# A change to a kernel

A Trainium2 kernel in raw Bass. Each change is traced through the code before it is run; then its result is given, and at the end why.

## The inputs

From the reference program:

~~~python
kernel_name = 'mk_gnn_resnorm_d4_gnn_r8_40c523'
~~~

The reference program's inputs, by name, type and shape:

~~~text
x: float32 [6250, 96]
src: int32 [106250]
dst: int32 [106250]
edge_attr_96: float32 [106250, 96]
edge_weight: float32 [106250]
L0_gnn_Wq: float32 [96, 96]
L0_gnn_bq: float32 [96]
L0_gnn_Wk: float32 [96, 96]
L0_gnn_bk: float32 [96]
L0_gnn_We: float32 [96, 96]
L0_gnn_be: float32 [96]
L0_gnn_Wv: float32 [96, 96]
L0_gnn_bv: float32 [96]
L1_gnn_W_self1: float32 [96, 96]
L1_gnn_W_neigh1: float32 [96, 96]
L1_gnn_W_pool: float32 [96, 96]
L1_gnn_b_pool: float32 [96]
L1_gnn_W_self2: float32 [96, 96]
L1_gnn_W_neigh2: float32 [96, 96]
L1_gnn_g1: float32 [96]
L1_gnn_beta1: float32 [96]
L1_gnn_g2: float32 [96]
L1_gnn_beta2: float32 [96]
L2_gnn_weight: float32 [96, 96]
L2_gnn_bias: float32 [96]
L3_gnn_W: float32 [96, 96]
L3_gnn_bias: float32 [96]
L3_gnn_gamma: float32 [96]
L3_gnn_beta: float32 [96]
~~~

## The kernel

This version passes the check below. Parts that the changes do not touch are left out, as marked.

~~~python
from contextlib import ExitStack
import concourse.bass as bass
from concourse import mybir
P = 128
TQ = 4
QE = TQ * P
GQ = 4
GP = GQ // 2
CT = 4
CN = CT * P
HEADS = 8
RJ = 8
PARTS = 3
# ... lines 14 to 20 left out
I32 = mybir.dt.int32
# ... lines 22 to 28 left out
def wait(eng, sem, value):
    if isinstance(value, int) and value <= 0:
        return
    if isinstance(sem, Signal):
        eng.wait_ge(sem.sem, value + sem.base)
    else:
        eng.wait_ge(sem, value)
# ... lines 36 to 39 left out
        self.sem, self.base = sem, base
class Steps:
    def __init__(self, eng, sem, pin):
        self.eng, self.sem, self.n, self.pin = eng, sem, 0, pin
    def did(self, ins):
        ins.then_inc(self.sem, 1)
        self.n += 1
    def settle(self):
        self.eng.wait_ge(self.sem, self.n)
def gnn_kernel(nc, N, E, dims, a):
    F = dims["F"]
    NT, QT, ET = node_tiles(N), q_tiles(N), edge_tiles(E)
    NP, NPQ, EP = NT * P, QT * P, ET * P
    NQ, NG = ET // TQ, ET // TQ // GQ
    NC = -(-NT // CT)
    QC = -(-QT // CT)
    RP = ET // RJ
    D = F // HEADS
    F1 = F + 1
    KV, PAIR = 2 * F, 2 * F
    SC = F + HEADS
    AGG = SC + 1
    ACC = NP + QE
    assert RP <= P and F % 32 == 0 and AGG <= P
# ... lines 64 to 70 stand in the diff
        left = N - min(N, (c + 1) * CN)
        return -(-(E - left) // QE) - 1
    TAIL = ready(0) // GQ
# ... lines 74 to 77 left out
    with ctx:
        def sb(name, shape, dt=F32):
            return ctx.enter_context(nc.sbuf_tensor(name, shape, dt))
        def sem(name):
            return ctx.enter_context(nc.semaphore(name))
        def sems(name, n):
            return [sem(f"{name}{m}") for m in range(n)]
        def dram(name, shape, dt=F32):
            return nc.dram_tensor(name, shape, dt, kind="Internal").ap()
        kv_table = dram("kv_table", (NPQ, KV))
        q_table = dram("q_table", (NPQ, PARTS * F), BF16)
        pair_table = dram("pair_table", (NP, PAIR))
        ci_table = dram("ci_table", (NP, F))
        h_table = dram("h_table", (NP, F))
        rank_rows = dram("rank_rows", (NQ, QE), BF16)
        keep_rows = dram("keep_rows", (NQ, QE), BF16)
        deg_row = dram("deg_row", (NT, P))
        ident = sb("ident", [P, P])
# ... lines 96 to 101 left out
        src_lo = sb("src_lo", [P, ET])
        src_hi = sb("src_hi", [P, ET])
# ... lines 104 to 107 left out
        part_max = sb("part_max", [P, 2])
# ... lines 109 to 123 stand in the diff
        w2_t = sb("w2_t", [F, F1])
        ib_t = sb("ib_t", [F, F1])
        row_one = sb("row_one", [F, F1])
        center = sb("center", [F, F])
        w3_c = sb("w3_c", [F, F])
# ... lines 129 to 134 left out
        bn_par = sb("bn_par", [F, 4])
        gamma = sb("gamma", [F1, F])
        beta = sb("beta", [P, F])
# ... lines 138 to 140 left out
        msg = sb("msg", [P, 2, TQ, AGG])
# ... lines 142 to 163 left out
        at = 0
# ... lines 165 to 168 left out
        attr = carve(GQ * QE)[0:F1].rearrange("f (k e) -> f k e", k=GQ)
# ... lines 170 to 172 left out
        at = 0
        keep_row = carve(GQ * QE // 2)[0:F].bitcast(BF16).rearrange("f (k e) -> f k e", k=GQ)
        scanned = carve(2 * QE)[0:F].rearrange("f (k e) -> f k e", k=2)
# ... lines 176 to 179 left out
        weight_col = src_hi
        x_cols = acc_max[0:F1, 0:NPQ]
# ... lines 182 to 192 stand in the diff
        keep_b = prep[2][0:RP, W // 2:W].bitcast(BF16)
# ... lines 194 to 200 stand in the diff
        gathered = acc_max[:, 4 * F + 2 * P:4 * F + 2 * P + 2 * CT * F].rearrange("p (b t f) -> p b t f", b=2, t=CT)
        bank = [ctx.enter_context(nc.psum_tensor(f"bank{n}", [P, 512], F32)) for n in range(8)]
# ... lines 203 to 205 left out
        beta_row = bank[7][:, 256:256 + F]
        def quad(b, w):
            return b[:, 0:TQ * w].rearrange("p (j f) -> p j f", j=TQ)
# ... lines 209 to 211 left out
        iota_over_hi = bank[7][:, 0:NT].rearrange("p (o e) -> p o e", o=1).to_broadcast([P, TQ, NT])
        made, made_col = sem("made"), sem("made_col")
        ready_v, ready_p = sem("ready_v"), sem("ready_p")
# ... lines 215 to 224 stand in the diff
        idx_in = sems("idx_in", GP)
        rows_in = sems("rows_in", GQ)
        attr_in, rank_in, keep_in = sems("attr_in", GP), sems("rank_in", GP), sems("keep_in", GP)
# ... lines 228 to 254 left out
        c_mm, c_leak, c_act, c_scale, c_table, c_outs = sem("c_mm"), sem("c_leak"), sem("c_act"), sem("c_scale"), sem("c_table"), sems("c_outs", 2)
        u_x, u_turned, u_cols, u_mm, u_done = (sem(f"u_{n}") for n in ("x", "turned", "cols", "mm", "done"))
# ... lines 257 to 263 stand in the diff
                if loop:
                    with eng.Fori(lo, hi) as i:
                        body(i, kind)
                else:
# ... lines 268 to 273 stand in the diff
        def side_tile(q, kind):
            return kind and (not isinstance(q, int) or q < NT)
        def static(q):
            return isinstance(q, int)
# ... lines 278 to 282 left out
        def load_idx(sp, g, h):
            sp.dma_start(src_idx[:, 2 * h:2 * h + 2, :], a["src_cols"][bass.ds(g * 2, 2)].rearrange("q p t -> p q t")).then_inc(idx_in[h], 16)
        def next_idx(sp, s, i, h):
            for k in (2 * h, 2 * h + 1):
                wait(sp, rows_in[k], s.rows + (i + 1) * 16 * TQ)
            sp.sem_inc(pin_sp, 1)
# ... lines 289 to 298 stand in the diff
                sp.dma_start(q_win[:, k, j, :], q_table[bass.ds(first[j], P), :]).then_inc(win_in[k], 16)
# ... lines 300 to 313 left out
        def _(sp):
# ... lines 315 to 372 stand in the diff
                for h in range(GP):
# ... lines 374 to 389 stand in the diff
            wait(sp, deg_copied, 1)
# ... lines 391 to 448 left out
        def _(pool):
            pool.memset(ident[:], 0.0).then_inc(made, 1)
            pool.wait_ge(made, 1)
            pool.affine_select(out=ident[:], in_=ident[:], compare_op=ALU.not_equal, fill=1.0, base=0,
                               pattern=[[-1, P]], channel_multiplier=1).then_inc(made, 1)
            pool.iota(iota_s[:], [[1, P]], base=0, channel_multiplier=0, allow_small_or_imprecise_dtypes=True).then_inc(made_col, 1)
# ... lines 455 to 466 stand in the diff
                wait(pool, relu_outs[b], 16 * len(range(b, NC, 2)))
# ... lines 468 to 471 left out
            for b in range(2):
                wait(pool, d_outs[b], 16 * len(range(b, NC, 2)))
# ... lines 474 to 482 stand in the diff
                pe.wait_ge(ready_v, 2 if c == 0 else 3)
                if c == 4:
# ... lines 485 to 510 stand in the diff
                return at
            def window(out, nrow, at, left, right):
                for j in range(TQ):
                    here = bass.ds(at[j], P) if j else slice(0, P)
                    mm = pe.matmul(out[0:nrow, here], left(j), right(j), start=(j == 0), stop=(j == TQ - 1), skip_group_check=True)
                return mm
            s0 = passes[0]
            def factors(q, i, k, js):
                if 0 in js:
                    wait(pe, attr_in[k // 2], (i + 1) * 16)
                    wait(pe, msg_done, q - 1)
# ... lines 522 to 528 stand in the diff
                if TQ - 1 in js:
                    mm.then_inc(q_done, 1)
            def aggregate0(q, k):
                at = offsets(q)
# ... lines 533 to 535 left out
                window(bank[4], AGG, at, lambda j: msg[:, k % 2, j, :], lambda j: same[:, k % 2, j, :]).then_inc(s0.agg_done.sem, 1)
            same0_ready = s0.same_done
# ... lines 538 to 543 stand in the diff
            def turn_x(c):
                wait(pe, a_x, c + 1)
                wait(pe, a_relu, c)
                for m, t in enumerate(tiles_of(c)):
                    tr = pe.transpose(bank[6][0:F, m * P:(m + 1) * P], x_nodes[:, t, :], ident[:])
                tr.then_inc(a_turned_x, 1)
# ... lines 550 to 560 stand in the diff
                    q = i * GQ + k
                    if not (static(q) and q == 0):
# ... lines 563 to 573 left out
                    if more:
# ... lines 575 to 581 stand in the diff
                    turn_sums(c)
# ... lines 583 to 594 left out
            def back(q, k):
                wait(pe, scan_done, q + 1)
                wait(pe, peak_done, q)
                if static(q):
# ... lines 599 to 605 stand in the diff
                wait(pe, s1.same_done, q + 1)
                wait(pe, s1.copied, q)
                window(bank[2], F, at, lambda j: rows[:, k, j, 0:F], lambda j: same[:, k % 2, j, :]).then_inc(s1.agg_done.sem, 1)
            def count(q, k):
                wait(pe, hot_done, q + 1)
                for j in range(TQ):
                    mm = pe.matmul(hist, hot_lo[:, k % 2, j, :], hot_hi[:, k % 2, j, :], start=(static(q) and q == 0 and j == 0),
# ... lines 613 to 620 left out
            def norm_parts(c):
                here = slice(c * CN, c * CN + len(tiles_of(c)) * P)
                n = len(tiles_of(c)) * P
# ... lines 624 to 632 stand in the diff
                    q = i * GQ + k
                    behind = not (static(q) and q == 0)
# ... lines 635 to 710 left out
            for c in ripe(NQ, 1):
                wait(pe, s3.copied, ready(c) + 1)
# ... lines 713 to 748 stand in the diff
                act.sem_inc(pin_act, 1)
                act.mul(part[0:nrow, k % 2:k % 2 + 1], dst[0:nrow, bass.ds(first, 1)], cont[0:nrow, bass.ds(q, 1)]).then_inc(counts(held), 1)
# ... lines 751 to 755 left out
                act.activation(dst[0:nrow, bass.ds(first, 1)], src[0:nrow, 0:1], ACT.Identity,
                               bias=part[0:nrow, k % 2:k % 2 + 1]).then_inc(counts(copied), 1)
# ... lines 758 to 765 stand in the diff
# ... lines 766 to 793 left out
            def first_pass(i, kind):
                for k in range(GQ):
# ... lines 796 to 799 left out
                    act.activation(msg[:, k % 2, :, F:SC], score[:], ACT.Exp).then_inc(exp_done, 1)
                    if not (static(q) and q == 0):
# ... lines 802 to 808 stand in the diff
# ... lines 809 to 918 left out
        def _(dve):
# ... lines 920 to 931 stand in the diff
                dve.tensor_tensor(rank_b.rearrange("p (j e) -> p j e", j=RJ), by_tile, by_tile[:, :, 0:1].to_broadcast([RP, RJ, P]),
                                  ALU.subtract).then_inc(ranked, 1)
                dve.tensor_tensor(keep_b, edge_i, prev_i, ALU.is_equal).then_inc(ranked, 1)
            def edge_columns():
                dve.wait_ge(s_cols, 48)
                st.did(dve.tensor_tensor(rank_last[:], rank_col[:].bitcast(I32), rank_last[:].bitcast(I32), ALU.not_equal))
                st.settle()
                st.did(dve.tensor_tensor(rank_col[:], rank_col[:].bitcast(I32), first_b, ALU.subtract))
                st.settle()
                st.did(dve.scalar_tensor_tensor(out=rank_last[:], in0=rank_col[:], scalar=1.0, in1=rank_last[:], op0=ALU.add, op1=ALU.mult))
                st.settle()
                st.did(dve.tensor_scalar(rank_last[:], rank_last[:], -1.0, None, ALU.add))
                dve.wait_ge(s_first, 16)
                dve.wait_ge(s_quads, 32)
                by_quad = starts[:].rearrange("o (q t) -> o q t", t=TQ)
                dve.tensor_tensor(offs[:].rearrange("o (q t) -> o q t", t=TQ), by_quad, by_quad[:, :, 0:1].to_broadcast([1, NQ, TQ]),
                                  ALU.subtract).then_inc(offs_done, 1)
                dve.tensor_tensor(cont[:], quad_i[:, 0, :], quad_i[:, 1, :], ALU.is_equal).then_inc(offs_done, 1)
# ... lines 950 to 956 stand in the diff
                dve.memset(ws2_t[:, F:F1], 0.0)
# ... lines 958 to 993 stand in the diff
# ... lines 994 to 1007 left out
            def norm_of(c, root, r, s):
# ... lines 1009 to 1012 left out
                if s is not None:
                    st.did(dve.scalar_tensor_tensor(out=s, in0=moments[:, c % 2, 0:n, 0], scalar=-1.0, in1=r, op0=ALU.mult, op1=ALU.mult))
                    st.settle()
            def nodes1(c):
# ... lines 1017 to 1022 stand in the diff
                st.settle()
                st.did(dve.reciprocal(z_inv[:, 0:n, :], z_inv[:, 0:n, :]))
# ... lines 1025 to 1038 left out
            def first_pass(i, kind):
                for k in range(GQ):
# ... lines 1041 to 1058 left out
                    dve.tensor_tensor(heads(msg[:, k % 2, :, 0:F]), heads(rows[:, k, :, F:KV]),
# ... lines 1060 to 1073 stand in the diff
                for c in ripe(slot, 1):
# ... lines 1075 to 1170 left out
            def nodes4(c):
# ... lines 1172 to 1174 left out
                for m, t in enumerate(tiles):
                    b = (bank[0], bank[1], bank[5], bank[6])[2 * (c % 2) + m // 2][:, (m % 2) * 2 * F:(m % 2 + 1) * 2 * F]
                    ins = dve.scalar_tensor_tensor(out=xu[:, t, :], in0=b, scalar=c_in[:, t:t + 1], in1=xu[:, t, :], op0=ALU.mult, op1=ALU.add)
# ... lines 1178 to 1209 left out
            def sum5(c):
# ... lines 1211 to 1213 left out
                for m, t in enumerate(tiles):
                    ins = dve.scalar_tensor_tensor(out=h_new[:, c % 2, m, :], in0=centred(c)[m][:, F:2 * F], scalar=r_all[:, t:t + 1],
# ... lines 1216 to 1256 left out
            dve.wait_ge(s_weight, 16)
# ... lines 1258 to 1267 stand in the diff
    src, dst = np.asarray(inputs["src"]), np.asarray(inputs["dst"])
    attr, weight = np.asarray(inputs["edge_attr_96"]), np.asarray(inputs["edge_weight"])
# ... lines 1270 to 1278 left out
    before = np.full((et * P,), -1, dst.dtype)
    before[1:] = dp[:-1]
    after = np.full((et * P,), -1, dst.dtype)
    after[:-1] = dp[1:]
    tiles = dp.reshape(et, P)
    return n, e, f, {
# ... lines 1285 to 1291 left out
        "quad_first": np.ascontiguousarray(tiles[::TQ, 0]).reshape(1, et // TQ),
        "quad_before": np.ascontiguousarray(before.reshape(et, P)[::TQ, 0]).reshape(1, et // TQ),
# ... lines 1294 to 1300 stand in the diff
    from concourse.bass_utils import run_bass_kernel_spmd as _run
# ... lines 1302 to 1310 left out
~~~

## The check

Each version is built for the chip and then run in the instruction-level simulator with its race detector on. The run must end, and the outputs must be finite and agree with the reference within bounds. A version can fail by a data race, a semaphore race, a deadlock, NaN or inf, wrong values, a read of memory that it has not written, or a refusal by the build. The simulator fills memory that was never written with NaN and refuses most reads of bytes that still belong to an earlier tile. The race detector takes semaphore waits and drains, with what follows from them, as order. Queue order serves between TensorE's matmuls and transposes, except in the row-tile case below; on another engine it does not order a compute instruction's write after an earlier compute instruction's read, whatever the distance. It also counts as data races, when nothing orders them, two engines on one PSUM bank and 32-partition quadrant, reads included; two matmuls from different row tiles of one tiling mode into one bank and quadrant; and two Pool instructions in which different Q7 cores both read or both write the same 16 partitions, the cores being counted from each operand's start partition. A wait on an engine's compute instruction covers its earlier compute instructions. Most reads of SBUF or PSUM bytes last written under another tensor's name are refused, padding included.

## Change 1, to the kernel above

~~~diff
--- before.py
+++ after.py
@@ -64,7 +64,7 @@
     def tiles_of(c, n=NT):
         return range(c * CT, min(n, (c + 1) * CT))
     def upper(c):
-        return sum(len(tiles_of(m, QT)) > 2 for m in range(c + 1))
+        return sum(len(tiles_of(m)) > 2 for m in range(c + 1))
     def valid(c):
         return min(N, (c + 1) * CN) - c * CN
     def ready(c):
@@ -109,15 +109,10 @@
         acc = sb("acc", [P, ACC])
         acc_max = sb("acc_max", [P, ACC])
         spare = sb("spare", [P, 2 * NP])
-        w_qkv = sb("w_qkv", [F1, 3 * F])
-        w_e = sb("w_e", [F1, F])
-        w_pool = sb("w_pool", [F1, F])
-        w_s1 = sb("w_s1", [F, F])
-        w_s2 = sb("w_s2", [F, F])
-        w_n1 = sb("w_n1", [F, F])
-        w_n2 = sb("w_n2", [F, F])
-        w_2 = sb("w_2", [F1, F])
-        w_3 = sb("w_3", [F, F])
+        weights = sb("weights", [F1, 11 * F])
+        w_q, w_e, w_pool, w_2 = (weights[:, m * F:(m + 1) * F] for m in (2, 3, 4, 5))
+        w_kv = weights[:, 0:2 * F]
+        w_s1, w_s2, w_n1, w_n2, w_3 = (weights[0:F, m * F:(m + 1) * F] for m in range(6, 11))
         ws1_t = sb("ws1_t", [F, F1])
         ws2_t = sb("ws2_t", [F, F1])
         wn1_t = sb("wn1_t", [F, F])
@@ -182,11 +177,15 @@
         x_turn = spare[0:F1, 0:NP]
         r_wide = spare[0:F, NP:2 * NP]
         xu = spare[:, 0:NT * 2 * F].rearrange("p (t w) -> p t w", t=NT)
-        q_all = spare[:, 0:QC * CT * PARTS * F // 2].bitcast(BF16).rearrange("p (c t w) -> p c t w", c=QC, t=CT)
-        at = QC * CT * PARTS * F // 2
+        at = NP
         W = RJ * P
         prep = [spare[:, at + m * W:at + (m + 1) * W] for m in range(3)]
         assert at + 3 * W + ET + 2 * NQ <= 2 * NP
+        QB = 4
+        q_words = CT * PARTS * F // 2
+        assert QB * q_words + 2 * CT * F <= 3 * W
+        q_all = spare[:, at:at + QB * q_words].bitcast(BF16).rearrange("p (b t w) -> p b t w", b=QB, t=CT)
+        q_full = spare[:, at + QB * q_words:at + QB * q_words + 2 * CT * F].rearrange("p (b t w) -> p b t w", b=2, t=CT)
         edge_i = prep[0][0:RP].bitcast(I32)
         prev_i = prep[1][0:RP].bitcast(I32)
         rank_b = prep[2][0:RP, 0:W // 2].bitcast(BF16)
@@ -194,7 +193,6 @@
         first_b = spare[:, at + 3 * W:at + 3 * W + ET].bitcast(I32)
         quad_i = spare[:, at + 3 * W + ET:at + 3 * W + ET + 2 * NQ].bitcast(I32).rearrange("p (m q) -> p m q", m=2)
         kv_out = acc[:, 0:3 * CT * KV].rearrange("p (b t w) -> p b t w", b=3, t=CT)
-        q_full = acc[:, 3 * CT * KV:3 * CT * KV + 2 * CT * F].rearrange("p (b t w) -> p b t w", b=2, t=CT)
         x_two = acc_max[:, 0:2 * F].rearrange("p (k f) -> p k f", k=2)
         x_two_t = acc_max[0:F1, 2 * F:2 * F + 2 * P].rearrange("f (k e) -> f k e", k=2)
         x_plus = acc_max[:, 2 * F + 2 * P:4 * F + 2 * P].rearrange("p (k f) -> p k f", k=2)
@@ -215,10 +213,11 @@
         pin_act, pin_dve, pin_sp, pin_pool = sem("pin_act"), sem("pin_dve"), sem("pin_sp"), sem("pin_pool")
         seq = sem("seq")
         x_in = sems("x_in", 5)
-        s_qkv, s_edges, s_first, s_cols, s_src, s_quads = (sem(f"s_{n}") for n in ("qkv", "edges", "first", "cols", "src", "quads"))
-        s_weights, s_nodes, s_weight = sem("s_weights"), sem("s_nodes"), sem("s_weight")
+        s_kv, s_edges, s_first, s_cols, s_src, s_quads = (sem(f"s_{n}") for n in ("kv", "edges", "first", "cols", "src", "quads"))
+        s_weights, s_rows, s_nodes, s_weight = sem("s_weights"), sem("s_rows"), sem("s_nodes"), sem("s_weight")
         kv_mm, kv_act, kv_dve, kv_outs = sem("kv_mm"), sem("kv_act"), sem("kv_dve"), sems("kv_outs", 3)
-        q_mm, q_scaled, q_rest, q_mid, q_split, q_out = (sem(f"q_{n}") for n in ("mm", "scaled", "rest", "mid", "split", "out"))
+        q_mm, q_scaled, q_rest, q_mid, q_split = (sem(f"q_{n}") for n in ("mm", "scaled", "rest", "mid", "split"))
+        q_outs = sems("q_outs", QB)
         ranked, rows_out, prep_done = sem("ranked"), sem("rows_out"), sem("prep_done")
         offs_done = sem("offs_done")
         turned_w, copied_w, prod_w, rhs_done = (sem(n) for n in ("turned_w", "copied_w", "prod_w", "rhs_done"))
@@ -257,7 +256,11 @@
         d_mm, d_sum, d_scale, d_table, d_outs = sem("d_mm"), sem("d_sum"), sem("d_scale"), sem("d_table"), sems("d_outs", 2)
         v_plus, v_done, ones_row = sem("v_plus"), sem("v_done"), sem("ones_row")
         e_mm, e_sum, e_scale, e_table, e_outs = sem("e_mm"), sem("e_sum"), sem("e_scale"), sem("e_table"), sems("e_outs", 2)
-        W_LOADS = 8 + 3 + 4 + 4
+        QUERIES = 6
+        PREP = 16
+        assert QC - QUERIES + 2 <= PREP - 4 and PREP % GQ == 0
+        def query(q):
+            return q + QUERIES if isinstance(q, int) and q + QUERIES < QC else None
         block = ctx.enter_context(nc.Block())
         def rolled(eng, body, parts):
             for lo, hi, loop, kind in parts:
@@ -268,6 +271,7 @@
                     for i in range(lo, hi):
                         body(i, kind)
         PLAIN = [(0, 1, False, True), (1, TAIL, True, True), (TAIL, NG, False, True)]
+        FIRST = [(0, PREP // GQ, False, True), (PREP // GQ, TAIL, True, True), (TAIL, NG, False, True)]
         SIDE = NT // GQ
         WITH_SIDE = [(0, 1, False, True), (1, SIDE, True, True), (SIDE, SIDE + 1, False, True),
                      (SIDE + 1, TAIL, True, False), (TAIL, NG, False, False)]
@@ -289,10 +293,19 @@
             load_idx(sp, h if static(i) and i == NG - 1 else i * GP + GP + h, h)
         def load_attr(sp, g, h):
             sp.dma_start(attr[0:F, 2 * h:2 * h + 2, :], a["attr_cols"][:, bass.ds(g * (2 * QE), 2 * QE)]).then_inc(attr_in[h], 16)
+        def load_rank(sp, g, h):
             sp.dma_start(rank_row[:, 2 * h:2 * h + 2, :], pair_row(rank_rows, g).to_broadcast([P, 2 * QE])).then_inc(rank_in[h], 16)
         def load_keep(sp, g, h):
             sp.dma_start(keep_row[:, 2 * h:2 * h + 2, :], pair_row(keep_rows, g).to_broadcast([F, 2 * QE])).then_inc(keep_in[h], 16)
+        def store_query(sp, c):
+            n = len(tiles_of(c, QT))
+            wait(sp, q_split, c + 1)
+            sp.dma_start(q_table.rearrange("(t p) w -> p t w", p=P)[:, c * CT:c * CT + n, :],
+                         q_all[:, c % QB, 0:n, :]).then_inc(q_outs[c % QB], 16)
         def load_windows(sp, q, k):
+            if static(q):
+                c = min(q, QC - 1)
+                wait(sp, q_outs[c % QB], (c // QB + 1) * 16)
             _, first = nc.values_load_multi_w_load_instructions(starts[0:1, bass.ds(q * TQ, TQ)], engines=[sp.engine],
                                                                 min_val=0, max_val=NPQ - P)
             for j in range(TQ):
@@ -315,58 +328,47 @@
             edges = (0, CN, 4 * CN, 7 * CN, 10 * CN, NPQ)
             def load_x(m):
                 sp.dma_start(x_cols[0:F, edges[m]:edges[m + 1]], a["x_cols"][:, edges[m]:edges[m + 1]]).then_inc(x_in[m], 16)
-            load_x(0)
-            for m, (w, b) in enumerate((("L0_gnn_Wq", "L0_gnn_bq"), ("L0_gnn_Wk", "L0_gnn_bk"),
-                                        ("L0_gnn_Wv", "L0_gnn_bv"))):
-                sp.dma_start(w_qkv[0:F, m * F:(m + 1) * F], a[w]).then_inc(s_qkv, 16)
-                sp.dma_start(w_qkv[F:F1, m * F:(m + 1) * F], a[b].rearrange("(o f) -> o f", o=1)).then_inc(s_qkv, 16)
-            for m in range(1, 5):
+            sp.dma_start(w_kv, a["weights"][:, 0:2 * F]).then_inc(s_kv, 16)
+            for m in range(5):
                 load_x(m)
             sp.dma_start(edge_i, a["dst_tiles"].rearrange("(p j) e -> p (j e)", j=RJ)).then_inc(s_edges, 16)
             sp.dma_start(prev_i, a["dst_before"].rearrange("(p j) e -> p (j e)", j=RJ)).then_inc(s_edges, 16)
             sp.dma_start(starts[:], a["tile_first"]).then_inc(s_first, 16)
+            sp.dma_start(weights[:, 2 * F:11 * F], a["weights"][:, 2 * F:11 * F]).then_inc(s_weights, 16)
             sp.dma_start(first_b, a["tile_first"].to_broadcast([P, ET])).then_inc(s_cols, 16)
             sp.dma_start(rank_col[:].bitcast(I32), a["dst_cols"]).then_inc(s_cols, 16)
             sp.dma_start(rank_last[:].bitcast(I32), a["dst_next"]).then_inc(s_cols, 16)
             sp.dma_start(quad_i[:, 0, :], a["quad_first"].to_broadcast([P, NQ])).then_inc(s_quads, 16)
             sp.dma_start(quad_i[:, 1, :], a["quad_before"].to_broadcast([P, NQ])).then_inc(s_quads, 16)
-            for c in range(QC):
+            sp.dma_start(beta[:], a["L3_gnn_beta"].rearrange("(o f) -> o f", o=1).to_broadcast([P, F])).then_inc(s_rows, 16)
+            load_idx(sp, 0, 0)
+            load_idx(sp, 1, 1)
+            for c in range(NC):
                 wait(sp, kv_act, c + 1)
                 wait(sp, kv_dve, upper(c))
-                n = len(tiles_of(c, QT))
+                n = len(tiles_of(c))
                 sp.dma_start(kv_table.rearrange("(t p) w -> p t w", p=P)[:, c * CT:c * CT + n, :],
                              kv_out[:, c % 3, 0:n, :]).then_inc(kv_outs[c % 3], 16)
-            load_idx(sp, 0, 0)
-            load_idx(sp, 1, 1)
-            wait(sp, ranked, 2)
-            sp.dma_start(rank_rows.rearrange("(p r) e -> p (r e)", p=RP), rank_b).then_inc(rows_out, 16)
-            sp.dma_start(keep_rows.rearrange("(p r) e -> p (r e)", p=RP), keep_b).then_inc(rows_out, 16)
-            for c in range(QC):
-                wait(sp, q_split, c + 1)
-                n = len(tiles_of(c, QT))
-                sp.dma_start(q_table.rearrange("(t p) w -> p t w", p=P)[:, c * CT:c * CT + n, :],
-                             q_all[:, c, 0:n, :]).then_inc(q_out, 16)
-            sp.dma_start(src_lo[:].bitcast(I32).rearrange("p (g t) -> p g t", t=TQ), a["src_cols"].rearrange("g p t -> p g t")).then_inc(s_src, 16)
-            for t, w, b in ((w_e, "L0_gnn_We", "L0_gnn_be"), (w_pool, "L1_gnn_W_pool", "L1_gnn_b_pool"),
-                            (w_2, "L2_gnn_weight", "L2_gnn_bias"), (w_s1, "L1_gnn_W_self1", None),
-                            (w_s2, "L1_gnn_W_self2", None), (w_n1, "L1_gnn_W_neigh1", None),
-                            (w_n2, "L1_gnn_W_neigh2", None), (w_3, "L3_gnn_W", None)):
-                sp.dma_start(t[0:F, :], a[w]).then_inc(s_weights, 16)
-                if b:
-                    sp.dma_start(t[F:F1, :], a[b].rearrange("(o f) -> o f", o=1)).then_inc(s_weights, 16)
-            for m, v in enumerate(("L1_gnn_g1", "L1_gnn_g2", "L1_gnn_beta1", "L1_gnn_beta2")):
-                sp.dma_start(bn_par[:, m:m + 1], a[v].rearrange("(f o) -> f o", o=1)).then_inc(s_weights, 16)
-            sp.dma_start(ib_t[:, F:F1], a["L3_gnn_bias"].rearrange("(f o) -> f o", o=1)).then_inc(s_weights, 16)
-            sp.dma_start(gamma[:], a["L3_gnn_gamma"].rearrange("(o f) -> o f", o=1).to_broadcast([F1, F])).then_inc(s_weights, 16)
-            sp.dma_start(beta[:], a["L3_gnn_beta"].rearrange("(o f) -> o f", o=1).to_broadcast([P, F])).then_inc(s_weights, 16)
-            sp.dma_start(rhs_u[F:F1, 0:F], a["L2_gnn_bias"].rearrange("(o f) -> o f", o=1)).then_inc(s_weights, 16)
+                if c == 5:
+                    wait(sp, ranked, 2)
+                    sp.dma_start(rank_rows.rearrange("(p r) e -> p (r e)", p=RP), rank_b).then_inc(rows_out, 16)
+                    sp.dma_start(keep_rows.rearrange("(p r) e -> p (r e)", p=RP), keep_b).then_inc(rows_out, 16)
+                if c == 8:
+                    wait(sp, ready_v, 5)
+                    for h in range(GP):
+                        load_attr(sp, h, h)
             sp.wait_ge(s_first, 16)
             sp.wait_ge(rows_out, 32)
-            sp.wait_ge(q_out, 16 * QC)
             for h in range(GP):
-                load_attr(sp, h, h)
-                for k in (2 * h, 2 * h + 1):
-                    load_windows(sp, k, k)
+                load_rank(sp, h, h)
+            for q in range(GQ):
+                store_query(sp, q)
+                load_windows(sp, q, q)
+            sp.dma_start(src_lo[:].bitcast(I32).rearrange("p (g t) -> p g t", t=TQ), a["src_cols"].rearrange("g p t -> p g t")).then_inc(s_src, 16)
+            sp.dma_start(bn_par[:], a["columns"]).then_inc(s_rows, 16)
+            sp.dma_start(ib_t[:, F:F1], a["L3_gnn_bias"].rearrange("(f o) -> f o", o=1)).then_inc(s_rows, 16)
+            sp.dma_start(gamma[:], a["L3_gnn_gamma"].rearrange("(o f) -> o f", o=1).to_broadcast([F1, F])).then_inc(s_rows, 16)
+            sp.dma_start(rhs_u[F:F1, 0:F], a["L2_gnn_bias"].rearrange("(o f) -> o f", o=1)).then_inc(s_rows, 16)
             sp.dma_start(x_nodes[:], a["x_nodes"]).then_inc(s_nodes, 16)
             s = passes[0]
             def first_pass(i, kind):
@@ -374,16 +376,21 @@
                     g = i * GP + h
                     next_idx(sp, s, i, h)
                     if not (static(i) and i == NG - 1):
+                        for k in (2 * h, 2 * h + 1):
+                            c = query(i * GQ + k if static(i) else i)
+                            if c is not None:
+                                store_query(sp, c)
                         wait(sp, q_done, g * 2 + 2)
                         sp.sem_inc(pin_sp, 1)
                         load_attr(sp, g + GP, h)
+                        load_rank(sp, g + GP, h)
                         for k in (2 * h, 2 * h + 1):
                             load_windows(sp, i * GQ + GQ + k, k)
                     if static(i):
                         for slot in (2 * g, 2 * g + 1):
                             for c in ripe(slot, 2):
                                 store_pair(sp, c)
-            rolled(sp, first_pass, PLAIN)
+            rolled(sp, first_pass, FIRST)
             for slot in (NQ, NQ + 1):
                 for c in ripe(slot, 2):
                     store_pair(sp, c)
@@ -455,12 +462,12 @@
             pool.iota(iota_col[:], [[0, 1]], base=0, channel_multiplier=1, allow_small_or_imprecise_dtypes=True).then_inc(made_col, 1)
             pool.wait_ge(made_col, 2)
             for n, (tile, value) in enumerate(((x_cols[F:F1, 4 * CN:NPQ], 1.0), (row_one[:], 0.0), (row_one[:, F:F1], 1.0),
-                                               (msg[:, :, :, SC:AGG], 1.0), (acc[:, 3 * CT * KV + 2 * CT * F:ACC], 0.0))):
+                                               (msg[:, :, :, SC:AGG], 1.0), (acc[:, 3 * CT * KV:ACC], 0.0), (x_turn[F:F1, :], 1.0))):
                 wait(pool, ready_p, n)
                 pool.memset(tile, value).then_inc(ready_p, 1)
-            pool.wait_ge(ready_p, 5)
+            pool.wait_ge(ready_p, 6)
             for b in range(3):
-                wait(pool, kv_outs[b], 16 * len(range(b, QC, 3)))
+                wait(pool, kv_outs[b], 16 * len(range(b, NC, 3)))
             edge_pass_pool(pool, passes[0], kv_table, KV, msg_done)
             for b in range(2):
                 wait(pool, x_outs[b], 16 * len(range(b, NC, 2)))
@@ -474,9 +481,8 @@
             edge_pass_pool(pool, passes[3], h_table, F, passes[3].agg_done)
         @block.tensor
         def _(pe):
-            pe.wait_ge(s_qkv, 16 * 6)
-            for c in range(QC):
-                mine = list(tiles_of(c, QT))
+            pe.wait_ge(s_kv, 16)
+            for c in range(NC):
                 for m, lo in enumerate((0, 1, 4, 7, 10)):
                     if c == lo:
                         pe.wait_ge(x_in[m], 16)
@@ -485,26 +491,33 @@
                     pe.wait_ge(ready_p, 1)
                 wait(pe, kv_act, c - 1)
                 wait(pe, kv_dve, upper(c - 2))
-                for m, t in enumerate(mine):
+                for m, t in enumerate(tiles_of(c)):
                     mm = pe.matmul(bank[2 * (c % 2) + m // 2][:, (m % 2) * KV:(m % 2 + 1) * KV], x_cols[:, t * P:(t + 1) * P],
-                                   w_qkv[:, F:3 * F], start=True, stop=True)
+                                   w_kv, start=True, stop=True)
                 mm.then_inc(kv_mm, 1)
+            pe.wait_ge(s_weights, 16)
+            def queries(c):
                 wait(pe, q_scaled, c - 1)
-                for m, t in enumerate(mine):
-                    mm = pe.matmul(bank[4 + c % 2][:, m * F:(m + 1) * F], x_cols[:, t * P:(t + 1) * P], w_qkv[:, 0:F], start=True, stop=True)
+                for m, t in enumerate(tiles_of(c, QT)):
+                    mm = pe.matmul(bank[5 + c % 2][:, m * F:(m + 1) * F], x_cols[:, t * P:(t + 1) * P], w_q, start=True, stop=True)
                 mm.then_inc(q_mm, 1)
-            pe.wait_ge(s_weights, 16 * W_LOADS)
-            pe.wait_ge(made, 2)
-            pe.wait_ge(prep_done, 1)
-            pe.wait_ge(kv_act, QC)
-            pe.wait_ge(kv_dve, upper(QC - 1))
-            for m, w in enumerate((w_s1, w_s2, w_n1)):
-                pe.transpose(bank[6][0:F, m * F:(m + 1) * F], w[:], ident[0:F, 0:F])
-            pe.transpose(bank[6][0:F, 3 * F:3 * F + F1], w_2[:], ident[0:F1, 0:F1])
-            pe.matmul(bank[3][0:F, 0:F], center[:], w_3[:], start=True, stop=True).then_inc(turned_w, 1)
-            pe.wait_ge(copied_w, 1)
-            pe.matmul(bank[6][0:F1, 0:F], w2_t[:], w3_c[:], start=True, stop=True)
-            pe.matmul(bank[6][0:F1, F:2 * F], ib_t[:], center[:], start=True, stop=True).then_inc(prod_w, 1)
+            for c in range(QUERIES):
+                queries(c)
+            pe.wait_ge(kv_act, NC)
+            pe.wait_ge(kv_dve, upper(NC - 1))
+            def turn_weights():
+                pe.wait_ge(made, 2)
+                pe.wait_ge(prep_done, 1)
+                pe.wait_ge(s_rows, 16 * 5)
+                pe.wait_ge(q_scaled, QC)
+                for m, w in enumerate((w_s1, w_s2, w_n1)):
+                    pe.transpose(bank[6][0:F, m * F:(m + 1) * F], w, ident[0:F, 0:F])
+                pe.transpose(bank[6][0:F, 3 * F:3 * F + F1], w_2, ident[0:F1, 0:F1])
+                pe.matmul(bank[5][0:F, 0:F], center[:], w_3, start=True, stop=True).then_inc(turned_w, 1)
+            def fold_weights():
+                pe.wait_ge(copied_w, 1)
+                pe.matmul(bank[6][0:F1, 0:F], w2_t[:], w3_c[:], start=True, stop=True)
+                pe.matmul(bank[6][0:F1, F:2 * F], ib_t[:], center[:], start=True, stop=True).then_inc(prod_w, 1)
             def offsets(q):
                 _, at = nc.values_load_multi_w_load_instructions(offs[0:1, bass.ds(q * TQ, TQ)], engines=[pe.engine],
                                                                  min_val=0, max_val=QE - P)
@@ -522,7 +535,7 @@
                     wait(pe, pick_done, q + 1)
                     wait(pe, win_in[k], (i + 1) * 16 * TQ)
                 for j in js:
-                    pe.matmul(quad(bank[k % 2], F)[:, j, :], attr[:, k, j * P:(j + 1) * P], w_e[:], start=True, stop=True)
+                    pe.matmul(quad(bank[k % 2], F)[:, j, :], attr[:, k, j * P:(j + 1) * P], w_e, start=True, stop=True)
                     for m in range(PARTS):
                         mm = pe.matmul(quad(bank[2 + k % 2], F)[:, j, :], pick[:, k % 2, j * P:(j + 1) * P],
                                        q_win[:, k, j, m * F:(m + 1) * F], start=(m == 0), stop=(m == PARTS - 1))
@@ -538,6 +551,7 @@
             def turn_sums(c):
                 wait(pe, s0.copied, ready(c) + 1)
                 wait(pe, a_sum, c)
+                pe.wait_ge(rhs_done, 1)
                 for m, t in enumerate(tiles_of(c)):
                     tr = pe.transpose(bank[5][:, m * AGG:(m + 1) * AGG], acc[0:AGG, t * P:(t + 1) * P], ident[0:AGG, 0:AGG])
                 tr.then_inc(a_turned, 1)
@@ -550,11 +564,10 @@
             def pool_x(c):
                 wait(pe, a_cols, c + 1)
                 for m, t in enumerate(tiles_of(c)):
-                    mm = pe.matmul(bank[6][:, m * F:(m + 1) * F], x_turn[:, t * P:(t + 1) * P], w_pool[:], start=True, stop=True)
+                    mm = pe.matmul(bank[6][:, m * F:(m + 1) * F], x_turn[:, t * P:(t + 1) * P], w_pool, start=True, stop=True)
                 mm.then_inc(a_pool, 1)
             pe.wait_ge(offs_done, 2)
-            pe.wait_ge(rhs_done, 1)
-            pe.wait_ge(ready_v, 5)
+            pe.wait_ge(ready_v, 6)
             factors(0, 0, 0, range(TQ))
             def first_pass(i, kind):
                 for k in range(GQ):
@@ -575,7 +588,13 @@
                         factors(*ahead, range(2, TQ))
                     for c in late:
                         pool_x(c)
-            rolled(pe, first_pass, PLAIN)
+                    if query(q) is not None:
+                        queries(query(q))
+                    if static(q) and q == QC - QUERIES:
+                        turn_weights()
+                    if static(q) and q == QC - QUERIES + 1:
+                        fold_weights()
+            rolled(pe, first_pass, FIRST)
             aggregate0(NQ - 1, GQ - 1)
             for slot in (NQ, NQ + 1):
                 for c in ripe(slot, 1):
@@ -599,7 +618,7 @@
                     for c in ripe(q, 2):
                         wait(pe, b_stat, c + 1)
                 for j in range(TQ):
-                    mm = pe.matmul(quad(bank[3], F)[:, j, :], scanned[:, k % 2, j * P:(j + 1) * P], w_n2[:], start=True, stop=True)
+                    mm = pe.matmul(quad(bank[3], F)[:, j, :], scanned[:, k % 2, j * P:(j + 1) * P], w_n2, start=True, stop=True)
                 mm.then_inc(back_done, 1)
             def sums(q, k):
                 at = offsets(q)
@@ -624,9 +643,9 @@
                 wait(pe, b_mean, c + 1)
                 wait(pe, max_copied, ready(c) + 1)
                 wait(pe, b_stat, c)
-                pe.matmul(bank[5][0:F, 0:n], w_s1[:], x_turn[0:F, here], start=True, stop=False)
-                pe.matmul(bank[5][0:F, 0:n], w_n1[:], acc[0:F, here], start=False, stop=True)
-                pe.matmul(bank[3][0:F, 0:n], w_s2[:], x_turn[0:F, here], start=True, stop=False)
+                pe.matmul(bank[5][0:F, 0:n], w_s1, x_turn[0:F, here], start=True, stop=False)
+                pe.matmul(bank[5][0:F, 0:n], w_n1, acc[0:F, here], start=False, stop=True)
+                pe.matmul(bank[3][0:F, 0:n], w_s2, x_turn[0:F, here], start=True, stop=False)
                 pe.matmul(bank[3][0:F, 0:n], ident[0:F, 0:F], acc_max[0:F, here], start=False, stop=True).then_inc(b_mm, 1)
             def second_pass(i, kind):
                 for k in range(GQ):
@@ -713,36 +732,42 @@
                 products(c, F1, rhs_5, e_sum, e_mm)
         @block.scalar
         def _(act):
-            def mid(c):
+            for c in range(NC):
+                n = min(2, len(tiles_of(c)))
+                wait(act, kv_mm, c + 1)
+                wait(act, kv_outs[c % 3], c // 3 * 16)
+                act.copy(kv_out[:, c % 3, 0:n, :], bank[2 * (c % 2)][:, 0:n * KV].rearrange("p (t w) -> p t w", t=n)).then_inc(kv_act, 1)
+            def queries(c):
+                n = len(tiles_of(c, QT))
+                wait(act, q_mm, c + 1)
+                wait(act, q_split, c - 1)
+                wait(act, q_outs[c % QB], c // QB * 16)
+                src = bank[5 + c % 2][:, 0:n * F].rearrange("p (t w) -> p t w", t=n)
+                act.mul(q_full[:, c % 2, 0:n, :], src, float(D) ** -0.5)
+                act.mul(q_all[:, c % QB, 0:n, 0:F], src, float(D) ** -0.5).then_inc(q_scaled, 1)
+            def middles(c):
                 n = len(tiles_of(c, QT))
                 wait(act, q_rest, c + 1)
-                act.copy(q_all[:, c, 0:n, F:2 * F], q_full[:, c % 2, 0:n, :]).then_inc(q_mid, 1)
-            for c in range(QC):
-                n = len(tiles_of(c, QT))
-                wait(act, kv_mm, c + 1)
-                wait(act, kv_outs[c % 3], c // 3 * 16)
-                act.copy(kv_out[:, c % 3, 0:2, :], bank[2 * (c % 2)][:, 0:2 * KV].rearrange("p (t w) -> p t w", t=2)).then_inc(kv_act, 1)
-                wait(act, q_mm, c + 1)
-                wait(act, q_split, c - 1)
-                src = bank[4 + c % 2][:, 0:n * F].rearrange("p (t w) -> p t w", t=n)
-                act.mul(q_full[:, c % 2, 0:n, :], src, float(D) ** -0.5)
-                act.mul(q_all[:, c, 0:n, 0:F], src, float(D) ** -0.5).then_inc(q_scaled, 1)
+                act.copy(q_all[:, c % QB, 0:n, F:2 * F], q_full[:, c % 2, 0:n, :]).then_inc(q_mid, 1)
+            act.wait_ge(rows_out, 32)
+            for c in range(QUERIES):
+                queries(c)
                 if c > 0:
-                    mid(c - 1)
-            mid(QC - 1)
-            act.wait_ge(turned_w, 1)
-            act.copy(ws1_t[:, 0:F], bank[6][0:F, 0:F])
-            act.copy(ws2_t[:, 0:F], bank[6][0:F, F:2 * F])
-            act.copy(wn1_t[:], bank[6][0:F, 2 * F:3 * F])
-            act.copy(w2_t[:], bank[6][0:F, 3 * F:3 * F + F1])
-            act.copy(rhs_u[0:F, F:2 * F], bank[3][0:F, 0:F])
-            act.copy(beta_row, beta[:])
-            act.copy(w3_c[:], bank[3][0:F, 0:F]).then_inc(copied_w, 1)
-            act.wait_ge(prod_w, 1)
-            act.copy(rhs_4[:, F:2 * F], bank[6][0:F, 0:F])
-            act.copy(rhs_4[:, 0:F], w_2[0:F, :])
-            act.copy(rhs_u[F:F1, F:2 * F], bank[6][F:F1, 0:F])
-            act.copy(rhs_5[:, 0:F], bank[6][0:F1, F:2 * F]).then_inc(rhs_done, 1)
+                    middles(c - 1)
+            def copy_weights():
+                act.wait_ge(turned_w, 1)
+                act.copy(ws1_t[:, 0:F], bank[6][0:F, 0:F])
+                act.copy(ws2_t[:, 0:F], bank[6][0:F, F:2 * F])
+                act.copy(wn1_t[:], bank[6][0:F, 2 * F:3 * F])
+                act.copy(w2_t[:], bank[6][0:F, 3 * F:3 * F + F1])
+                act.copy(rhs_u[0:F, F:2 * F], bank[5][0:F, 0:F])
+                act.copy(w3_c[:], bank[5][0:F, 0:F]).then_inc(copied_w, 1)
+            def copy_folded():
+                act.wait_ge(prod_w, 1)
+                act.copy(rhs_4[:, F:2 * F], bank[6][0:F, 0:F])
+                act.copy(rhs_4[:, 0:F], w_2[0:F, :])
+                act.copy(rhs_u[F:F1, F:2 * F], bank[6][F:F1, 0:F])
+                act.copy(rhs_5[:, 0:F], bank[6][0:F1, F:2 * F]).then_inc(rhs_done, 1)
             def spread(q, k, dst, nrow, src, part, summed, held, copied):
                 first = act.value_load(starts[0:1, bass.ds(q * TQ, 1)], min_val=0, max_val=N)
                 wait(act, copied, q)
@@ -758,8 +783,8 @@
             s0 = passes[0]
             act.wait_ge(s_first, 16)
             act.wait_ge(offs_done, 2)
-            act.wait_ge(ready_p, 5)
-            act.wait_ge(ready_v, 5)
+            act.wait_ge(ready_p, 6)
+            act.wait_ge(ready_v, 6)
             def spread0(q, k):
                 spread(q, k, acc, AGG, bank[4], part_sum, s0.agg_done, s0.held, s0.copied)
             def root(c, var, done, of=None, out=None):
@@ -802,7 +827,15 @@
                         spread0(q - 1, (k - 1) % GQ)
                     if static(q):
                         nodes1(q)
-            rolled(act, first_pass, PLAIN)
+                        if q < QC - QUERIES + 1:
+                            middles(q + QUERIES - 1)
+                        if query(q) is not None:
+                            queries(query(q))
+                        if q == QC - QUERIES:
+                            copy_weights()
+                        if q == QC - QUERIES + 1:
+                            copy_folded()
+            rolled(act, first_pass, FIRST)
             spread0(NQ - 1, GQ - 1)
             for slot in (NQ, NQ + 1):
                 nodes1(slot)
@@ -920,12 +953,15 @@
             dve.memset(eps[:], LN_EPS).then_inc(ready_v, 1)
             dve.memset(x_cols[F:F1, 0:CN], 1.0).then_inc(ready_v, 1)
             dve.memset(x_cols[F:F1, CN:4 * CN], 1.0).then_inc(ready_v, 1)
-            dve.memset(attr[F:F1, :, :], 1.0).then_inc(ready_v, 1)
             st = Steps(dve, seq, pin_dve)
+            def rest(c):
+                n = len(tiles_of(c, QT))
+                wait(dve, q_scaled, c + 1)
+                dve.tensor_tensor(q_full[:, c % 2, 0:n, :], q_full[:, c % 2, 0:n, :], q_all[:, c % QB, 0:n, 0:F], ALU.subtract).then_inc(q_rest, 1)
             def split(c):
                 n = len(tiles_of(c, QT))
                 wait(dve, q_mid, c + 1)
-                dve.tensor_tensor(q_all[:, c, 0:n, 2 * F:3 * F], q_full[:, c % 2, 0:n, :], q_all[:, c, 0:n, F:2 * F], ALU.subtract).then_inc(q_split, 1)
+                dve.tensor_tensor(q_all[:, c % QB, 0:n, 2 * F:3 * F], q_full[:, c % 2, 0:n, :], q_all[:, c % QB, 0:n, F:2 * F], ALU.subtract).then_inc(q_split, 1)
             def edge_rows():
                 dve.wait_ge(s_edges, 32)
                 by_tile = edge_i.rearrange("p (j e) -> p j e", j=RJ)
@@ -950,7 +986,9 @@
             def constants():
                 dve.wait_ge(made, 2)
                 dve.wait_ge(made_col, 2)
+                dve.wait_ge(s_rows, 16)
                 dve.tensor_copy(iota, iota_s[:])
+                dve.tensor_copy(beta_row, beta[:])
                 dve.tensor_copy(ib_t[:, 0:F], ident[0:F, 0:F])
                 dve.tensor_copy(rhs_u[0:F, 0:F], ident[0:F, 0:F])
                 dve.memset(ws1_t[:, F:F1], 0.0)
@@ -958,36 +996,45 @@
                 st.did(dve.tensor_scalar(center[:], ident[0:F, 0:F], -1.0 / F, None, ALU.add))
                 st.settle()
                 dve.sem_inc(prep_done, 1)
-            for c in range(QC):
-                n = len(tiles_of(c, QT))
-                wait(dve, kv_mm, c + 1)
-                wait(dve, kv_outs[c % 3], c // 3 * 16)
+            for c in range(NC):
+                n = len(tiles_of(c))
                 if n > 2:
+                    wait(dve, kv_mm, c + 1)
+                    wait(dve, kv_outs[c % 3], c // 3 * 16)
                     dve.tensor_copy(kv_out[:, c % 3, 2:n, :], bank[2 * (c % 2) + 1][:, 0:(n - 2) * KV].rearrange("p (t w) -> p t w", t=n - 2)).then_inc(kv_dve, 1)
-                wait(dve, q_scaled, c + 1)
-                dve.tensor_tensor(q_full[:, c % 2, 0:n, :], q_full[:, c % 2, 0:n, :], q_all[:, c, 0:n, 0:F], ALU.subtract).then_inc(q_rest, 1)
+                if c == 0:
+                    dve.memset(attr[F:F1, 0:2, :], 1.0).then_inc(ready_v, 1)
+                if c == 1:
+                    dve.memset(attr[F:F1, 2:4, :], 1.0).then_inc(ready_v, 1)
+                if c == 3:
+                    edge_rows()
+                if c == 6:
+                    constants()
+                if c == 8:
+                    edge_columns()
+            dve.wait_ge(kv_act, NC)
+            dve.memset(bank[2][:, TQ * F:QE], 0.0)
+            dve.memset(bank[4][:], 0.0).then_inc(ready_v, 1)
+            for c in range(QUERIES):
+                rest(c)
                 if c > 0:
                     split(c - 1)
-                if c == 3:
-                    edge_rows()
-                if c == 5:
-                    constants()
-                if c == 7:
-                    edge_columns()
-            split(QC - 1)
-            dve.memset(bank[2][:, TQ * F:QE], 0.0)
-            dve.memset(bank[4][:], 0.0).then_inc(ready_v, 1)
-            dve.wait_ge(s_src, 16)
-            st.did(dve.tensor_scalar(src_hi[:].bitcast(I32), src_lo[:].bitcast(I32), P.bit_length() - 1, None, ALU.arith_shift_right))
-            st.settle()
-            st.did(dve.tensor_scalar(src_lo[:].bitcast(I32), src_lo[:].bitcast(I32), P - 1, None, ALU.bitwise_and))
-            st.settle()
-            for part in (src_lo, src_hi):
-                st.did(dve.tensor_copy(part[:], part[:].bitcast(I32)))
-            st.settle()
-            dve.wait_ge(rhs_done, 1)
-            st.did(dve.tensor_tensor(rhs_5[:, F:2 * F], rhs_5[:, 0:F], gamma[:], ALU.mult))
-            st.settle()
+            def sources(step):
+                if step == 0:
+                    dve.wait_ge(s_src, 16)
+                    st.did(dve.tensor_scalar(src_hi[:].bitcast(I32), src_lo[:].bitcast(I32), P.bit_length() - 1, None, ALU.arith_shift_right))
+                    st.settle()
+                if step == 1:
+                    st.did(dve.tensor_scalar(src_lo[:].bitcast(I32), src_lo[:].bitcast(I32), P - 1, None, ALU.bitwise_and))
+                    st.settle()
+                if step == 2:
+                    dve.tensor_copy(src_lo[:], src_lo[:].bitcast(I32))
+                    st.did(dve.tensor_copy(src_hi[:], src_hi[:].bitcast(I32)))
+                    st.settle()
+                if step == 3:
+                    dve.wait_ge(rhs_done, 1)
+                    st.did(dve.tensor_tensor(rhs_5[:, F:2 * F], rhs_5[:, 0:F], gamma[:], ALU.mult))
+                    st.settle()
             def one_hot(out, base, values, q, n):
                 return dve.tensor_tensor(out, base, over(values[:, bass.ds(q * TQ, TQ)], n), ALU.is_equal)
             s0 = passes[0]
@@ -1017,6 +1064,8 @@
                 n = len(tiles_of(c))
                 here = slice(c * CT, c * CT + n)
                 turned = bank[5][:, 0:n * AGG].rearrange("p (t w) -> p t w", t=n)
+                if c == 0:
+                    dve.wait_ge(s_nodes, 16)
                 wait(dve, a_turned, c + 1)
                 st.did(dve.tensor_scalar(z_inv[:, 0:n, :], turned[:, :, F:SC], 1e-6, None, ALU.add))
                 dve.tensor_copy(deg_in[:, here], turned[:, :, SC])
@@ -1060,14 +1109,16 @@
                                       weight_of[k % 2].rearrange("p j (h o) -> p j h o", o=1).to_broadcast([P, TQ, HEADS, D]),
                                       ALU.mult).then_inc(msg_done, 1)
                     if static(q):
-                        if q < GQ:
-                            wait(dve, q_out, 16 * QC)
-                            dve.memset(x_turn[F:F1, q * NP // GQ:(q + 1) * NP // GQ], 1.0)
+                        if q < QC - QUERIES + 1:
+                            split(q + QUERIES - 1)
+                        if query(q) is not None:
+                            rest(query(q))
+                        if PREP - 4 <= q < PREP:
+                            sources(q - PREP + 4)
                         for c in ripe(q, 1):
                             nodes1(c)
-            dve.wait_ge(s_nodes, 16)
             picks(0, 0, 0)
-            rolled(dve, first_pass, PLAIN)
+            rolled(dve, first_pass, FIRST)
             for slot in (NQ, NQ + 1):
                 for c in ripe(slot, 2):
                     scale1(c)
@@ -1258,10 +1309,11 @@
             rolled(dve, fourth_pass, WITH_SIDE)
             for slot in (NQ, NQ + 1, NQ + 2):
                 nodes5_at(slot)
-_WEIGHTS = ['L0_gnn_Wq', 'L0_gnn_bq', 'L0_gnn_Wk', 'L0_gnn_bk', 'L0_gnn_We', 'L0_gnn_be', 'L0_gnn_Wv', 'L0_gnn_bv',
-            'L1_gnn_W_self1', 'L1_gnn_W_neigh1', 'L1_gnn_W_pool', 'L1_gnn_b_pool', 'L1_gnn_W_self2',
-            'L1_gnn_W_neigh2', 'L1_gnn_g1', 'L1_gnn_beta1', 'L1_gnn_g2', 'L1_gnn_beta2', 'L2_gnn_weight',
-            'L2_gnn_bias', 'L3_gnn_W', 'L3_gnn_bias', 'L3_gnn_gamma', 'L3_gnn_beta']
+_MATRICES = [('L0_gnn_Wk', 'L0_gnn_bk'), ('L0_gnn_Wv', 'L0_gnn_bv'), ('L0_gnn_Wq', 'L0_gnn_bq'), ('L0_gnn_We', 'L0_gnn_be'),
+             ('L1_gnn_W_pool', 'L1_gnn_b_pool'), ('L2_gnn_weight', 'L2_gnn_bias'), ('L1_gnn_W_self1', None),
+             ('L1_gnn_W_self2', None), ('L1_gnn_W_neigh1', None), ('L1_gnn_W_neigh2', None), ('L3_gnn_W', None)]
+_COLUMNS = ['L1_gnn_g1', 'L1_gnn_g2', 'L1_gnn_beta1', 'L1_gnn_beta2']
+_ROWS = ['L2_gnn_bias', 'L3_gnn_bias', 'L3_gnn_gamma', 'L3_gnn_beta']
 def laid_out(inputs):
     import numpy as np
     x = np.asarray(inputs["x"])
@@ -1294,7 +1346,10 @@
         "src_cols": np.ascontiguousarray(padded(src, et * P, n).reshape(et // TQ, TQ, P).transpose(0, 2, 1)),
         "weight_cols": np.ascontiguousarray(padded(weight, et * P, 0).reshape(et, P).T),
         "attr_cols": np.ascontiguousarray(padded(attr, et * P, 0).T),
-        **{name: np.ascontiguousarray(inputs[name]) for name in _WEIGHTS},
+        "weights": np.concatenate([np.concatenate([np.asarray(inputs[w]), np.asarray(inputs[b])[None] if b else np.zeros((1, f), x.dtype)])
+                                   for w, b in _MATRICES], axis=1),
+        "columns": np.stack([np.asarray(inputs[name]) for name in _COLUMNS], axis=1),
+        **{name: np.ascontiguousarray(inputs[name]) for name in _ROWS},
     }
 def kernel(**inputs):
     import concourse.bacc as _bacc
~~~

### Trace

1. The diff, in order.
 - `upper` counts over `tiles_of(m)` (NT), not QT.
 - Nine weight tensors become views of `weights`, filled from one input array.
 - `at = NP`. `q_all` shrinks to QB = 4 slots. It and `q_full` overlay `prep` in `spare`; `q_full` leaves `acc`.
 - Semaphores: `s_kv`, `s_rows` and `q_outs` (4 of them) are new; `s_qkv` and `q_out` are gone.
 - `QUERIES = 6`, `PREP = 16`, `query(q)` and the `FIRST` schedule are added.
 - SP gets `store_query` and a wait in `load_windows`; `load_rank` is split off, and the prologue and first pass are rewritten.
 - Pool zeroes more of `acc` and sets the `x_turn` ones row (`ready_p` 6).
 - PE, ACT and DVE move queries 6 and up, the weight folding and the source split into the first pass. Query banks become 5 and 6.
 - Host: `weights` and `columns` are packed; the `_ROWS` inputs stay separate arrays.

2. Does the q overlay fit? `q_words` = 4·3·F/2 = 6F. `QB*q_words + 2*CT*F` = 24F + 8F = 32F, and 3W = 3·8·128 = 3072. `F % 32 == 0` and `AGG = F + 9 <= P` give F ≤ 96, so 32F ≤ 3072. The assert holds, exactly at F = 96. `first_b` begins at `at + 3*W` and `quad_i` behind it, and both are untouched.

3. Can ACT write `q_all` while `edge_i`, `prev_i`, `rank_b` or `keep_b` is still in use? ACT does `act.wait_ge(rows_out, 32)` first. SP issued both row stores after `wait(sp, ranked, 2)`, and the second `ranked` increment sits on the last DVE reader of `prev_i`. Both DMA reads are finished at 32. All of these are views of `spare`, so the name check is met too. This closes.

4. Who writes the weight bytes before use? `w_kv` spans columns 0 to 2F with all 97 rows, filled under `s_kv`, which PE awaits. Columns 2F to 11F come under `s_weights`, awaited before `queries`. The host order is Wk, Wv, Wq, We, pool, L2, s1, s2, n1, n2, W3, which matches indices 0 to 10. `bn_par` takes four columns in the order g1, g2, beta1, beta2, as before. `s_rows` gets five DMAs (beta, bn_par, ib_t, gamma, rhs_u), and `turn_weights` waits for 80. `constants` waits for 16, when only beta has been issued at that point in SP's order; later row DMAs follow the rank rows and query stores. Could one of those increments meet the 16 instead? SP issues them after `store_query(0)` waits `q_split`, and DVE reaches its first `split` only after `constants`. So the wait is met by beta alone.

5. Banks. The kv matmuls use banks 0 to 3; DVE clears banks 2 and 4 after `dve.wait_ge(kv_act, NC)`, with its own bank 1/3 copies earlier in its stream. Queries use banks 5 and 6, with PE waiting on `q_scaled` c-1. `turn_weights` uses banks 5 and 6 after `q_scaled` = QC. `turn_sums` reuses bank 5 after `rhs_done`. No conflict shows.

6. Query slots. ACT `queries(c)` waits `q_split` c-1 for `q_full[c % 2]`, and `q_outs[c % QB]` at `c // QB * 16`. For c = 4 that is `q_outs[0]` ≥ 16, met by chunk 0's store. For c = 5 it is `q_outs[1]` ≥ 16, met by chunk 1's. For c = 8 it is `q_outs[0]` ≥ 32, which needs a second store on that semaphore.

7. Which chunks does SP store? Prologue: `for q in range(GQ): store_query(sp, q)` gives chunks 0, 1, 2, 3. First pass: `c = query(i * GQ + k if static(i) else i)` with `query(q)` = q + 6. At i = 0 the four values are 6, 7, 8, 9; at i = 1 they are 10, 11, 12, 13, as far as QC - 1. Where are chunks 4 and 5 stored? The printed prologue runs unbroken from the prologue stores to `def first_pass`, and the first-pass body is printed too. No other call to `store_query` is there. PE, ACT and DVE compute chunks 0 to 5 up front (`range(QUERIES)`, with split(5) at q = 0), so SP's prologue bound of 4 does not match the 6. QC exceeds 10, since `edges` puts 10·CN below NPQ, so `query` does return numbers at these trips.

8. Who waits for chunk 4? `load_windows` with a static q has `c = min(q, QC - 1)` and `wait(sp, q_outs[c % QB], (c // QB + 1) * 16)`. Prologue q = 0 to 3 wait for 16 on each of the four semaphores, all met. In first_pass i = 0, h = 0, SP runs `next_idx`, then `store_query(6)` and `store_query(7)`, then the `q_done` wait, then `load_windows(sp, 4, 0)`. That waits `q_outs[0]` ≥ 32.

9. Can the first two stores pass, so that this wait is reached? `store_query(7)` needs `q_split` = 8, which DVE reaches with split(7) at q = 2. Quads 0 to 3 have their attr, rank and windows from the prologue, and of SP's stores ACT `queries(6)` and `queries(7)` need only `q_outs[2]` and `q_outs[3]` ≥ 16. If SP does not pass, it is blocked even earlier.

10. Can anything else raise `q_outs[0]` from 16 to 32? Only `store_query` increments it, for c = 0, 8, 12. Chunk 8 is stored at i = 0, h = 1, k = 2, later in SP's own stream than the wait. SP is the sole issuer, so the wait can never be met. ACT `queries(8)`, at q = 2, also waits `q_outs[0]` ≥ 32 and stalls for good. PE then lacks windows for quad 4, and Pool, DVE and ACT stop behind it.

11. Would the missing rows show first as a read of unwritten `q_table`? The wait in step 8 stands before the window load for quad 4. Windows of quads 0 to 3 end at or before row (q+1)·512 if every node has an edge, which is the assumption `ready` rests on. So no unwritten row is read before the stall.

12. Weighing. Overlay, weights and banks close on named waits. The missing stores of chunks 4 and 5 are certain on every schedule, and they leave SP waiting for an increment that only its own later instruction could give. The forecast is a deadlock in the first trip of the first pass; a race in lines left out remains a small possibility.

Verdict before the run: it deadlocks (chance of passing: 4 in 100).

### Result

The version deadlocked.

~~~text
DeadlockException: Deadlock detected!
simulate(): machine quiescent with 8 timeline(s) still parked — deadlock:
  Core 0: SP waits for an instruction of its own.
  The program has branches, so an instruction said to be still to come may never run.
  Core 0: SP is stuck at I-382 (TensorLoad, kernel.py:309): q_outs0 (Sem135) is 16 and must be >= 32. SP I-498 (DMACopy, kernel.py:303) would add 16, but comes 36 instructions after this wait, on the same engine; 1 more instruction would add to it.
  Core 0: ACT is stuck at I-12165 (Activation, kernel.py:746): q_outs0 (Sem135) is 16 and must be >= 32. SP I-498 (DMACopy, kernel.py:303) would add 16, but comes 36 instructions after I-382, where SP is stuck; 1 more instruction would add to it.
  Core 0: DVE is stuck at I-17133 (TensorTensor, kernel.py:960): q_scaled (Sem131) is 8 and must be >= 9. ACT I-12166 (Activation, kernel.py:747) would add 1, but comes 1 instruction after I-12165, where ACT is stuck; 4 more instructions would add to it.
  Core 0: PL is stuck at I-2726 (RegisterAlu, just before kernel.py:452): idx_in1 (Sem148) is 16 and must be >= 32. SP I-496 (DMACopy, kernel.py:288) would add 16, but comes 35 instructions after I-382, where SP is stuck; 21 more instructions would add to it.
  Core 0: PE is stuck at I-3572 (EventSemaphore, just before kernel.py:538): pick_done (Sem163) is 4 and must be >= 5. DVE I-17136 (TensorScalarPtr, kernel.py:1044) would add 1, but comes 2 instructions after I-17133, where DVE is stuck;
~~~

## Trying a fix

Steps 7, 8 and 10 found it: SP I-382 needs `q_outs0` at 32, but I-498 is its own later store of chunk 8, since chunks 4 and 5 have none. A repair must store both; pairing store and window numbers in the first pass does so without an earlier wait.

~~~diff
--- before.py
+++ after.py
@@ -378,6 +378,6 @@
                     if not (static(i) and i == NG - 1):
                         for k in (2 * h, 2 * h + 1):
-                            c = query(i * GQ + k if static(i) else i)
-                            if c is not None:
+                            c = i * GQ + GQ + k if static(i) else QC
+                            if c < QC:
                                 store_query(sp, c)
                         wait(sp, q_done, g * 2 + 2)
~~~

Trip i now stores chunks 4i+4 to 4i+7, each before the windows that wait for it. Chunk 5 needs `split(5)` at quad 0, and chunk 7 needs quad 2, both supplied by the prologue. ACT `queries(8)` then finds `q_outs[0]` at 32 from chunk 4. QC is at most 16, so the static trips store all. The stall hid most of the first pass, so a race in its left-out lines remains the main risk. Chance of passing: 77 in 100.

The patched version passed the check.

The run confirms the cause: with chunks 4 and 5 stored, the first pass ends and the outputs agree; the patched version was not run on a chip. The patch cures the fault; beyond the `q_split` wait that stands before every store, it adds none. It gives up the two-chunk lead of SP's stores over the windows that wait for them. Keeping `query` there and storing chunks 4 and 5 at the end of SP's prologue would be another place to mend.

## Why change 1 failed

The rule comes from the code: a wait can be met only by increments that do not themselves stand behind it, and stores split between a prologue and a loop have to cover every chunk that a wait counts.

The version before the change stored all QC chunks in SP's prologue and waited `16 * QC` before any window load.

A chip would be harmed (not run): SP cannot pass a wait that only its own later DMA would meet, and the Trainium skill's page on hangs lists unsatisfiable semaphore waits as a cause.

The trace in hindsight. Steps 7, 8 and 10 decided it.

Step 10 is false in part: "PE then lacks windows for quad 4, and Pool, DVE and ACT stop behind it". PE is parked on `pick_done`, 4 against 5. It waits for DVE, DVE for ACT at `q_scaled`, and ACT for `q_outs0`. Pool waits for SP's `idx_in1`. None is stuck behind PE.

Step 4's "97 rows" takes F as 96, as the list of inputs has it.

The message settles QC: `q_scaled` stands at 8, and the 9th increment and 4 more make 13, which agrees with the stores 0, 8, 12 of step 10.

Step 11 rests on an assumption about the graph. Step 5 covers bank 6 in the pass without the left-out calls of `turn_x`. The pass of the patched version showed no conflict there.

To carry over. When a block of up-front stores is split between a prologue and a pipelined loop, list the chunk numbers that each part stores and check that the union has no gap. Then check each wait's count against the increments that can happen without it: those issued before it on the same engine, and those of other engines that do not themselves depend on it.
